# A change to a kernel

A Trainium2 kernel in raw Bass for eight cores. Each change is traced through the code before it is run; then its result is given, and at the end why.

## The inputs

From the reference program:

~~~python
kernel_name = 'mk_adaln_d1_jaxref_1024_30a9f1'
~~~

The reference program's inputs, by name, type and shape, before any split over the cores:

~~~text
L0_attn_x: float32 [8, 4096, 1024]
L0_attn_ln1_w: float32 [1024]
L0_attn_ln1_b: float32 [1024]
L0_attn_q_w: float32 [1024, 1024]
L0_attn_q_b: float32 [1024]
L0_attn_k_w: float32 [1024, 1024]
L0_attn_k_b: float32 [1024]
L0_attn_v_w: float32 [1024, 1024]
L0_attn_v_b: float32 [1024]
L0_attn_o_w: float32 [1024, 1024]
L0_attn_o_b: float32 [1024]
L0_attn_ln2_w: float32 [1024]
L0_attn_ln2_b: float32 [1024]
L0_attn_fc_w: float32 [4096, 1024]
L0_attn_fc_b: float32 [4096]
L0_attn_proj_w: float32 [1024, 4096]
L0_attn_proj_b: float32 [1024]
L0_ffn_w_gate: float32 [4096, 1024]
L0_ffn_w_up: float32 [4096, 1024]
L0_ffn_w_down: float32 [1024, 4096]
L0_c: float32 [8, 1024]
L0_wmod: float32 [1024, 6144]
~~~

## The kernel

This version passes the check below. Parts that the changes do not touch are left out, as marked.

~~~python
import numpy as np
import ml_dtypes
from contextlib import ExitStack
import concourse.bass as bass
import concourse.mybir as mybir
from concourse.bass_utils import run_bass_kernel_spmd
F32 = mybir.dt.float32
BF16 = mybir.dt.bfloat16
FP8 = mybir.dt.float8e4
I32 = mybir.dt.int32
AF = mybir.ActivationFunctionType
ALU = mybir.AluOpType
AX = mybir.AxisListType.X
D = 1024
H = 16
INNER = 4096
KC = D // 128
# ... lines 18 to 20 left out
CX = 256
def build_nc(ttot=TTOT):
    NX = ttot // CX
    NP = NX
    NT = ttot // 128
# ... lines 26 to 47 left out
    scr_w8 = [dscr("scr_g8", [D, INNER], FP8), dscr("scr_u8", [D, INNER], FP8),
# ... lines 49 to 54 left out
    BASE = 16512
# ... lines 56 to 108 left out
    Uw = at("Uw", 0, [128, KC, INNER], FP8, extra=229344 - 32768 - BASE)
# ... lines 110 to 112 left out
    xq = at("xq", 108, [128, D], BF16)
    xqT = [at("xqT%d" % b, 110 + 2 * b, [128, KC, 128], BF16) for b in range(2)]
# ... lines 115 to 130 left out
    ident = sm("ident_s", [128, 128], BF16)
# ... lines 132 to 163 left out
    P = [psal("P%d" % i) for i in range(8)]
    TR = P[3][:, :].bitcast(BF16)
    XB = [P[0], P[1], P[2]]
    SA, SB, NUM, DEN = P[4], P[5], P[6], P[7]
    PB = [P[4], P[5], P[6], P[0], P[1], P[2]]
# ... lines 169 to 179 left out
    xn_out = sem("xn_out")
    tr_mm = sem("tr_mm"); ev_out = sem("ev_out")
# ... lines 182 to 184 left out
    at_ln = sem("at_ln"); at_SA = sem("at_SA"); at_SB = sem("at_SB"); at_mask = sem("at_mask")
    at_den = sem("at_den"); at_nd = sem("at_nd"); at_rec = sem("at_rec"); at_num = sem("at_num")
# ... lines 187 to 195 left out
    ptr_mm = sem("ptr_mm"); pev_out = sem("pev_out")
    fc_mm = sem("fc_mm"); gelu_out = sem("gelu_out")
    pj_mm = sem("pj_mm"); pj_t = sem("pj_t"); pj_g = sem("pj_g"); pj_out = sem("pj_out")
# ... lines 199 to 207 left out
    u_in = [sem("u_in%d" % i) for i in range(4)]
# ... lines 209 to 212 left out
    f_t = sem("f_t"); f_sc = sem("f_sc"); f_q = sem("f_q"); f_xq = sem("f_xq")
    f_xqT = [sem("f_xqT%d" % b) for b in range(2)]
    f_g = sem("f_g"); f_u = sem("f_u"); f_sg = sem("f_sg"); f_p = sem("f_p")
# ... lines 216 to 225 left out
    xuse = []
    xidx = {}
    def xadd(key, rel, val):
        xidx[key] = len(xuse)
        xuse.append((rel, val))
    def slots(c):
        return SLOTS0 if c == 0 else SLOTS
    def slot_number(c, sl):
        return slots(c)[:sl].count(slots(c)[sl])
    for c in range(NX):
        for sl, kind in enumerate(slots(c)):
            n = slot_number(c, sl)
            if kind == "kq":
                xadd(("kq", c, n), kq_act, 16 * c + 2 * n + 2)
            elif kind == "v":
                xadd(("v", c, n), v_out, 4 * c + n + 1)
            elif c >= 2:
                xadd(("o", c - 2, n), o_out, 4 * (c - 2) + n + 1)
# ... lines 244 to 250 stand in the diff
            n = OAFTER.index(u)
            xadd(("o", NX - 2, n), o_out, 4 * (NX - 2) + n + 1)
    for n in range(4):
# ... lines 254 to 269 stand in the diff
        return hb[(c % 4) * 2 + j]
    def x2_stored(c, j):
        return x2_st[2 * (c % 2) + j], 16 * (c // 2 + 1)
    bg = [[] for _ in range(NP)]
    stats = [("stat", w, b) for w in range(3) for b in range(64)]
    tern = [("tern", w, b) for w in range(3) for b in range(64)]
    CT = NP - 2
    CS = (CT + 1) * 7 // 16
    MODC = [CS + 1, CS + 3]
# ... lines 279 to 286 left out
    share(stats, list(range(CS + 1)), [5] + [10] * CS)
    tch = list(range(CS + 1, CT + 1))
    share(tern, tch, [6 if c in MODC else 10 for c in tch])
    bgflat = [st for c in range(NP) for st in bg[c]]
    bgbase = [0]
    for c in range(NP):
        bgbase.append(bgbase[-1] + len(bg[c]))
    nterns = {}
    tcount = 0
    for q, st in enumerate(bgflat):
        if st[0] == "tern":
# ... lines 298 to 301 left out
    for q, st in enumerate(bgflat):
        if st[0] == "mod":
# ... lines 304 to 306 left out
    for q in range(32):
        gsteps.setdefault(1 + q * (CM - 1) // 32, []).append(q)
# ... lines 309 to 327 left out
        elif c in MODC:
# ... lines 329 to 335 left out
    with nc.Block() as block:
        @block.sync
        def _(s):
# ... lines 339 to 399 left out
            for c in range(NX + 1):
# ... lines 401 to 446 left out
                if c > 0:
                    s.wait_ge(at_num, 4 * c)
# ... lines 449 to 477 left out
            def bg_store(q):
                kind, w, b = bgflat[q]
                if kind == "tern":
                    n = nterns[q]
                    s.wait_ge(prep_used, q + 1)
                    s.dma_start(out=bg_block(scr_w8[w], w, b), in_=pf8[n % 4][:]
# ... lines 484 to 492 left out
            def tr_q(i):
                s.wait_ge(f_xq, i + 1)
                if i >= 2:
                    s.wait_ge(f_u, 8 * (i - 1))
                s.dma_start_transpose(out=xqT[i % 2][:], in_=xq[:]).then_inc(f_xqT[i % 2], 16)
            def x1_load(i):
                s.wait_ge(x1_st[i % 2], 16 * (i // 2 + 1))
                if i < 4:
                    last = (2 * NP - 2) % 4
                    s.wait_ge(pj_out, 4 * NP if i in (last, last + 1) else 4 * (NP - 1))
# ... lines 503 to 506 left out
            for c in range(NP):
                parts = bg_parts(c)
                if c > 0 and c + 1 < NP:
# ... lines 510 to 517 left out
                bg_loads(parts[0])
                bg_loads(parts[1])
                if c == NP - 1:
# ... lines 521 to 525 left out
                        s.wait_ge(w8_st[i], 16 * n)
                    for t, r in ((sbt, 0), (cb1, 1), (gbt, 2)):
                        s.dma_start(out=t[:], in_=scr_mod[r:r + 1, :].partition_broadcast(128)
# ... lines 529 to 542 stand in the diff
                        if c == MODC[m] + 1 and pi == 5:
                            s.wait_ge(mod_fix, 17 + m)
                            s.dma_start(out=scr_mod[m:m + 1, :], in_=acc[0:1, :]
                                        ).then_inc(row_st, 16)
                    if pi % 2 == 1:
                        j = (pi - 2) // 2
                        i = 2 * c + j
# ... lines 550 to 557 stand in the diff
                if i > 1:
                    s.wait_ge(f_d, 2 * (i - 1))
                for q in range(4):
# ... lines 561 to 566 left out
            tr_q(1)
            for i in range(NT + 1):
                if i < NT:
                    tr_p4(i)
                if i > 0:
# ... lines 572 to 576 left out
                    if i + 3 < NT:
                        x1_load(i + 3)
                if i + 2 < NT:
                    tr_q(i + 2)
            for i in range(4):
                s.wait_ge(out_st[i], 32 * (NT // 4))
        @block.gpsimd
        def _(g):
# ... lines 585 to 620 left out
            for c in range(-1, NX):
                if c + 1 < NX:
# ... lines 623 to 627 left out
                        i = 2 * (c + 1) + j
                        rstd(ln_ag2, i + 1, mv2[j], va_out, 2 * (2 * (c + 1)) + 2 + j + 1, va[j],
                             rs2[j], ln_rs2)
# ... lines 631 to 636 stand in the diff
                    for j in range(2):
                        rstd(p_ag, j + 1, mv[j], va_out, 4 * NX + j + 1, va[j], rs[j], p_rs)
                if 0 <= c < NX - 4:
# ... lines 640 to 651 left out
            for c in range(1, NP):
# ... lines 653 to 655 left out
            for i in range(NT):
                rstd(f_ag, i + 1, mv[0], va_out, 4 * NX + 2 * NP + i + 1, va[0], rs[0], f_rs)
        @block.tensor
        def _(t):
            t.wait_ge(silu_done, 1)
            mb = [P[0], P[1], P[2], P[4]]
            for kc in range(KC):
                t.wait_ge(wm_in[kc % 3], 16 * (kc // 3 + 1))
                for n in range(4):
                    mm = t.matmul(out=mb[n][:], lhsT=siluc[:, kc:kc + 1].broadcast_to((128, 128)),
                                  rhs=wm[kc % 3][:, 512 * n:512 * (n + 1)],
                                  start=(kc == 0), stop=(kc == KC - 1))
                mm.then_inc(wm_used, 1)
            def tr_half(src, r):
                for kc in range(4 * r, 4 * r + 4):
                    o = (kc % 4) * CX
                    for j in range(2):
                        mm = t.transpose(out=TR[:, o + 128 * j:o + 128 * j + 128],
                                         in_=src[j][:, 128 * kc:128 * (kc + 1)],
                                         identity=ident[:])
                return mm
            def tr_x(c, r):
                if r == 0:
                    t.wait_ge(xn_out, 2 * c + 2)
                if 8 * c + 4 * r > 0:
                    t.wait_ge(ev_out, 8 * c + 4 * r)
                tr_half(xn, r).then_inc(tr_mm, 1)
            def tr_p(c, r):
                if r == 0:
                    t.wait_ge(xn2_out, 2 * c + 2)
                if c == 0 and r == 0:
                    t.wait_ge(ev_out, 8 * NX)
                else:
                    t.wait_ge(pev_out, 8 * c + 4 * r)
                tr_half(xn2, r).then_inc(ptr_mm, 1)
            def xbank(kind, c, i):
                u = xidx[(kind, c, i)]
                if u >= 3:
                    rel, val = xuse[u - 3]
                    t.wait_ge(rel, val)
                return XB[u % 3]
            def attn_S(a):
                c, st = a // 4, a % 4
                if st == 0:
                    t.wait_ge(kd_in, 64 * (c + 1))
                    t.wait_ge(qd_in, 64 * (c + 1))
                if a > 0:
                    t.wait_ge(at_mask, 2 * a)
                for gi in range(4):
                    g = 4 * st + gi
                    for th, bank, done in ((0, SA, at_SA), (1, SB, at_SB)):
                        mm = t.matmul(out=bank[:, 128 * gi:128 * (gi + 1)],
                                      lhsT=Kd[64 * th:64 * th + 64, g::16],
                                      rhs=Qd[64 * th:64 * th + 64, g::16],
                                      start=True, stop=True)
                        if gi == 3:
                            mm.then_inc(done, 1)
            def attn_ND(a):
                c, st = a // 4, a % 4
                t.wait_ge(at_mask, 2 * a + 2)
                if a > 4 * (NX - 1):
                    t.wait_ge(at_rec, a)
                elif a > 0:
                    t.wait_ge(at_ln, a)
                s0, s1 = Sm
                t.matmul(out=DEN[0:64, :], lhsT=ones64[:], rhs=s0[:], start=True, stop=True)
                t.matmul(out=DEN[64:128, :], lhsT=ones64[:], rhs=s1[:], start=True, stop=True
                         ).then_inc(at_den, 1)
                if st == 0:
                    t.wait_ge(vg_in, 32 * (c + 1))
                if a > 0:
                    t.wait_ge(at_num, a)
                for gi in range(4):
                    for th, smx in ((0, s0), (1, s1)):
                        mm = t.matmul(out=NUM[64 * th:64 * th + 64, 128 * gi:128 * (gi + 1)],
                                      lhsT=Vg[:, 16 * th + 4 * st + gi, :],
                                      rhs=smx[:, 128 * gi:128 * (gi + 1)], start=True, stop=True)
                mm.then_inc(at_nd, 1)
# ... lines 734 to 738 left out
            def o_use(c, n):
                bank = xbank("o", c, n)
                if n == 0:
                    t.wait_ge(am_in[c % 2], 64 * (c // 2 + 1))
                j, hf = n // 2, n % 2
                for kc in range(KC):
                    mm = t.matmul(out=bank[:], lhsT=amid[c % 2][:, kc, 128 * j:128 * (j + 1)],
                                  rhs=Wo[:, kc, 512 * hf:512 * (hf + 1)],
                                  start=(kc == 0), stop=(kc == KC - 1))
                mm.then_inc(o_mm, 1)
            def fc_use(c, u, bank):
                xt = xn2T[c % 2]
                for b in range(2):
                    oc = FCORD[2 * u + b]
# ... lines 753 to 760 left out
                    for kc in range(KC):
                        mm = t.matmul(out=bank[:, CX * b:CX * b + CX],
                                      lhsT=Wt[:, kc, f0:f0 + 128], rhs=xt[:, kc, :],
                                      start=(kc == 0), stop=(kc == KC - 1))
# ... lines 765 to 771 stand in the diff
                    n = slot_number(c, sl)
                    if c > 0:
                        a0 = 4 * (c - 1)
                        if sl in NAT:
                            attn_ND(a0 + NAT.index(sl))
                        if sl in SAT:
                            attn_S(a0 + SAT.index(sl))
                    if kind == "kq":
# ... lines 780 to 783 left out
                        Wt = Wk if n < 4 else Wq
                        bank = xbank("kq", c, n)
# ... lines 786 to 791 stand in the diff
                                              stop=(kc == KC - 1))
                            mm.then_inc(kq_mm, 1)
                    elif kind == "v":
                        if c == 0 and n == 0:
                            t.wait_ge(wv_in, 16)
                        bank = xbank("v", c, n)
                        j, hf = n // 2, n % 2
                        for kc in range(KC):
                            mm = t.matmul(out=bank[:], lhsT=xt[:, kc, 128 * j:128 * (j + 1)],
                                          rhs=Wv[:, kc, 512 * hf:512 * (hf + 1)],
                                          start=(kc == 0), stop=(kc == KC - 1))
                        mm.then_inc(v_mm, 1)
                    elif c >= 2:
                        o_use(c - 2, n)
                    back = sl - len(slots(c))
                    if c == 0 and back in (-3, -1):
                        tr_x(1, (back + 3) // 2)
                    elif c > 0 and sl in (11, 13):
                        if c + 1 < NX:
                            tr_x(c + 1, (sl - 11) // 2)
                        else:
                            tr_p(0, (sl - 11) // 2)
                if c == CM:
                    t.wait_ge(gx_step, 32)
                    for n in range(4):
                        bank = xbank("m", 0, n)
                        t.matmul(out=bank[:], lhsT=onecol[:].broadcast_to((128, 128)),
                                 rhs=gacc[n // 2][:, 512 * (n % 2):512 * (n % 2) + 512],
                                 start=True, stop=True).then_inc(mod_mm, 1)
# ... lines 821 to 838 stand in the diff
                t.wait_ge(rel, val)
                return PB[w % 6]
            def pj_mms(c, u, bank, kcs, first, last):
                j, n = u // 2, u % 2
                for kc in kcs:
                    mm = t.matmul(out=bank[:], lhsT=hid[:, (kc + 16) % 32, 128 * j:128 * (j + 1)],
                                  rhs=PJ[:, kc, 512 * n:512 * (n + 1)],
# ... lines 846 to 856 stand in the diff
                            tr_p(1, u // 2)
            for c in range(1, NP):
# ... lines 859 to 865 stand in the diff
                for u in range(4):
                    for m in range(2):
                        if c == MODC[m] + 1 and u % 2 == 0:
# ... lines 869 to 872 left out
                            t.matmul(out=P[7][:], lhsT=onecol[:].broadcast_to((128, 128)),
                                     rhs=acc[:, 256 * u:256 * u + 512], start=True, stop=True
                                     ).then_inc(mod_mm, 1)
                    bank = pbank("p", c, u)
                    if u == 0:
                        for q in range(8):
# ... lines 879 to 900 stand in the diff
                            mm = t.matmul(out=GB[n % 2][:], lhsT=xqT[i % 2][:, kc, :],
                                          rhs=Gw[:, kc, 512 * n:512 * (n + 1)],
                                          start=(kc == 0), stop=(kc == KC - 1))
                        mm.then_inc(f_g, 1)
                        if k >= 2:
                            t.wait_ge(f_p, k - 1)
                        for kc in range(KC):
                            mm = t.matmul(out=UB[n % 2][:], lhsT=xqT[i % 2][:, kc, :],
                                          rhs=Uw[:, kc, 512 * n:512 * (n + 1)],
                                          start=(kc == 0), stop=(kc == KC - 1))
                        mm.then_inc(f_u, 1)
                if i > 0:
                    if i == 1:
                        t.wait_ge(d_in, 16)
                    for n in range(2):
                        if i > 1:
                            t.wait_ge(f_o, 2 * (i - 2) + n + 1)
                        bank = P[5 + n]
                        for kc in range(32):
                            if n == 0 and kc % 8 == 0:
                                t.wait_ge(f_pT[kc // 8], 16 * i)
                            mm = t.matmul(out=bank[:], lhsT=pT[(i - 1) % 2][:, kc, :],
                                          rhs=Dw[:, kc, 512 * n:512 * (n + 1)],
                                          start=(kc == 0), stop=(kc == 31))
                        mm.then_inc(f_d, 1)
        @block.vector
        def _(v):
# ... lines 928 to 932 left out
            def ln_stats(i):
                c, j = i // 2, i % 2
                v.wait_ge(x_in[j], 16 * (c + 1))
                if c > 0:
                    v.wait_ge(ln_ag2, 2 * (c - 1) + j + 1)
                v.bn_stats(out=sts[j][:, 0, :], in_=xr[j][:, 0:512])
                v.bn_stats(out=sts[j][:, 1, :], in_=xr[j][:, 512:1024]).then_inc(ln_st, 1)
            def ln_aggr(i):
# ... lines 941 to 946 left out
            def ln_center(i):
# ... lines 948 to 951 left out
                v.scalar_tensor_tensor(out=hbt(c, j)[:], in0=xr[j][:], scalar=mv[j][:, 0:1],
                                       in1=g1[:], op0=ALU.subtract, op1=ALU.mult
                                       ).then_inc(ln_t, 1)
            def ln_scale(i):
# ... lines 956 to 958 left out
                v.scalar_tensor_tensor(out=hbt(c, j)[:], in0=hbt(c, j)[:], scalar=rs[j][:],
                                       in1=sa[:], op0=ALU.mult, op1=ALU.add).then_inc(ln_h, 1)
            def ln_stats2(i):
# ... lines 962 to 965 left out
            def ln_aggr2(i):
                j = i % 2
                v.wait_ge(ln_st2, i + 1)
                if i >= 2:
                    v.wait_ge(ln_nb, i - 1)
                v.bn_aggr(out=mv2[j][:], in_=sts[j][:]).then_inc(ln_ag2, 1)
            def ln_nbias(i):
                j = i % 2
                v.wait_ge(ln_rs2, i + 1)
                if i >= 2:
                    v.wait_ge(xn_out, i - 1)
                v.scalar_tensor_tensor(out=nb[j][:], in0=mv2[j][:, 0:1], scalar=-1.0,
                                       in1=rs2[j][:], op0=ALU.mult, op1=ALU.mult
# ... lines 979 to 1002 left out
            def p_nbias(i):
                j = i % 2
                v.wait_ge(p_rs, i + 1)
                if i >= 2:
                    v.wait_ge(xn2_out, i - 1)
                else:
                    v.wait_ge(xn_out, 2 * NX)
# ... lines 1010 to 1015 stand in the diff
                ln_aggr(i)
            v.wait_ge(wm_used, KC)
            for n, b in enumerate((P[2], P[4])):
# ... lines 1019 to 1021 left out
            ln_center(0)
            for n, b in enumerate((P[0], P[1])):
                v.tensor_copy(out=sa[:, 512 * n:512 * (n + 1)], in_=b[:]).then_inc(mod_out, 1)
            v.wait_ge(mod_out, 4)
            ln_scale(0)
            ln_center(1)
            ln_stats2(0)
            ln_aggr2(0)
            ln_scale(1)
            ln_nbias(0)
# ... lines 1032 to 1039 stand in the diff
                j, n = i // 2, i % 2
                v.wait_ge(v_mm, 4 * c + i + 1)
                if c > 0 and i % 2 == 0:
# ... lines 1043 to 1046 left out
            def elu(c, k):
                U = 8 * c + k
                st = Kst if k < 4 else Qst
# ... lines 1050 to 1055 left out
                v.scalar_tensor_tensor(
                    out=st[:, kk:kk + 2, :].rearrange("p a t -> p (a t)"),
                    in0=Eb[U % 2][:], scalar=1.0, in1=Rb[U % 2][:],
                    op0=ALU.min, op1=ALU.add).then_inc(kq_out, 1)
            def masks(a):
# ... lines 1061 to 1063 left out
                v.tensor_tensor(out=Sm[0][:], in0=SA[:], in1=mask[:], op=ALU.mult
                                ).then_inc(at_mask, 1)
                v.wait_ge(at_SB, a + 1)
                v.tensor_tensor(out=Sm[1][:], in0=SB[:], in1=mask[:], op=ALU.mult
                                ).then_inc(at_mask, 1)
            def quotient(a):
                c, st = a // 4, a % 4
                if c == NX - 1:
                    v.wait_ge(at_den, a + 1)
                    if a >= 1:
                        v.wait_ge(at_num, a)
                    v.reciprocal(out=rec[:], in_=DEN[:]).then_inc(at_rec, 1)
                v.wait_ge(at_nd, a + 1)
                v.wait_ge(at_rec, a + 1)
                if st == 0 and c > 0:
                    v.wait_ge(am_in[(c - 1) % 2], 64 * ((c - 1) // 2 + 1))
                v.tensor_tensor(
                    out=amidB[:, :, :].rearrange("p h (t g) -> p (h t) g", g=16)[
                        :, :, 4 * st:4 * st + 4],
                    in0=NUM[:, :].rearrange("p (g k) -> p k g", g=4),
                    in1=rec[:, :].rearrange("p (g k) -> p k g", g=4),
                    op=ALU.mult).then_inc(at_num, 1)
            def o_evac(c, i):
                j, n = i // 2, i % 2
                v.wait_ge(o_mm, 4 * c + i + 1)
                if i % 2 == 0:
                    v.wait_ge(xn_out, 2 * c + j + 1)
                hh = hbt(c, j)[:, 512 * n:512 * (n + 1)]
                v.tensor_tensor(out=hh, in0=XB[xidx[("o", c, i)] % 3][:], in1=hh, op=ALU.add
                                ).then_inc(o_out, 1)
            def ga_step(q):
# ... lines 1095 to 1097 left out
                if q % 16 < 2:
                    v.tensor_scalar(out=dst, in0=gring[q % 4][:], scalar1=siluc[:, 0:1],
                                    scalar2=None, op0=ALU.mult).then_inc(gx_step, 1)
                else:
                    v.wait_ge(gx_step, q - 1)
                    v.scalar_tensor_tensor(out=dst, in0=gring[q % 4][:],
                                           scalar=siluc[:, kc:kc + 1], in1=dst, op0=ALU.mult,
                                           op1=ALU.add).then_inc(gx_step, 1)
            def signed(dst, f0):
                for hf in range(2):
                    hs = slice(512 * hf, 512 * (hf + 1))
                    v.scalar_tensor_tensor(out=gsc[0][:], in0=dst[:, hs], scalar=-1.0,
                                           in1=dst[:, hs], op0=ALU.mult, op1=ALU.max
                                           ).then_inc(mod_fix, 1)
                    v.tensor_scalar(out=gsc[1][:], in0=dst[:, hs], scalar1=0.0, scalar2=2.0,
                                    op0=ALU.is_ge, op1=ALU.mult).then_inc(mod_fix, 1)
# ... lines 1114 to 1116 left out
                    v.wait_ge(mod_fix, f0 + 4 * hf + 3)
                    v.scalar_tensor_tensor(out=dst[:, hs], in0=gsc[1][:], scalar=-1.0,
                                           in1=gsc[0][:], op0=ALU.add, op1=ALU.mult
# ... lines 1120 to 1138 stand in the diff
                if nxt:
                    ln_center(i0)
                v_evac(c, 0)
                elu(c, 1)
                if nxt:
                    ln_center(i1)
                    ln_scale(i0)
                elu(c, 2)
                if att:
                    masks(a0)
                if nxt:
                    ln_scale(i1)
                if o2:
                    o_evac(c - 2, 0)
                if nxt:
                    ln_stats2(i0)
                v_evac(c, 1)
                if nxt:
                    ln_stats2(i1)
                if att:
                    masks(a0 + 1)
                    quotient(a0)
# ... lines 1161 to 1164 left out
                if nxt:
                    ln_aggr2(i0)
                    ln_aggr2(i1)
                if o2:
                    o_evac(c - 2, 1)
# ... lines 1170 to 1176 stand in the diff
                    masks(a0 + 2)
                elu(c, 4)
                if att:
                    quotient(a0 + 1)
# ... lines 1181 to 1185 left out
                if o2:
                    o_evac(c - 2, 2)
                if att:
                    masks(a0 + 3)
                    quotient(a0 + 2)
# ... lines 1191 to 1194 left out
                if c + 2 < NX:
                    ln_stats(2 * (c + 2))
                if att:
                    quotient(a0 + 3)
                if o2:
                    o_evac(c - 2, 3)
                if c + 2 < NX:
                    ln_stats(2 * (c + 2) + 1)
                if c == CM:
                    for n in range(4):
                        v.wait_ge(mod_mm, n + 1)
                        v.tensor_copy(out=gacc[n // 2][:, 512 * (n % 2):512 * (n % 2) + 512],
                                      in_=XB[xidx[("m", 0, n)] % 3][:]).then_inc(mod_ev, 1)
                    v.wait_ge(mod_ev, 4)
# ... lines 1209 to 1220 stand in the diff
                p_obias(i)
            for i in range(2, 4):
# ... lines 1223 to 1225 left out
            for i in range(2, 4):
                p_nbias(i)
            def bg_step(q):
                kind, w, b = bgflat[q]
                v.wait_ge(prep_in[q % 3], 16 * (q // 3 + 1))
                src = prep[q % 3]
                if kind == "mod":
                    kc, hf = b // 2, b % 2
                    k = 16 * (w - 1) + b
                    dst = acc[:, 512 * hf:512 * (hf + 1)]
                    if b < 2:
                        if w > 1:
                            v.wait_ge(mod_mm, 2 * w + 2)
                            v.wait_ge(row_st, 16 * w + 16)
                        v.tensor_scalar(out=dst, in0=src[:], scalar1=siluc[:, 0:1], scalar2=None,
                                        op0=ALU.mult).then_inc(acc_step, 1)
                    else:
                        v.wait_ge(acc_step, k - 1)
                        v.scalar_tensor_tensor(out=dst, in0=src[:], scalar=siluc[:, kc:kc + 1],
                                               in1=dst, op0=ALU.mult, op1=ALU.add
                                               ).then_inc(acc_step, 1)
                    v.wait_ge(acc_step, k + 1)
                    v.sem_inc(prep_used, 1)
                elif kind == "stat":
                    v.tensor_reduce(out=psums[:, 64 * w + b:64 * w + b + 1], in_=src[:], axis=AX,
                                    op=ALU.add, apply_absolute_value=True).then_inc(prep_used, 1)
                else:
                    n = nterns[q]
                    si = src[:, :].bitcast(I32)
                    v.tensor_scalar(out=si, in0=src[:], scalar1=rw[:, w:w + 1], scalar2=None,
                                    op0=ALU.mult).then_inc(prep_int, 1)
                    v.wait_ge(prep_int, n + 1)
                    if n >= 4:
                        v.wait_ge(w8_st[n % 4], 16 * (n // 4))
                    v.tensor_scalar(out=pf8[n % 4][:], in0=si, scalar1=1.0, scalar2=-1.0,
                                    op0=ALU.min, op1=ALU.max, saturate=False
                                    ).then_inc(prep_used, 1)
# ... lines 1263 to 1268 left out
            def pj_evac(c, u):
                j, n = u // 2, u % 2
# ... lines 1271 to 1277 stand in the diff
                v.tensor_tensor(out=xs, in0=bank[:], in1=xs, op=ALU.add).then_inc(pj_t, 1)
                if k == 0:
                    v.wait_ge(rows_in, 32)
                v.wait_ge(pj_t, k + 1)
                v.tensor_tensor(out=xs, in0=xs, in1=gat[:, hs], op=ALU.mult).then_inc(pj_g, 1)
# ... lines 1283 to 1286 left out
            def mod_finish(m, hf):
                v.wait_ge(mod_mm, 2 * m + 3 + hf)
                v.tensor_scalar(out=acc[:, 512 * hf:512 * (hf + 1)], in0=P[7][:],
# ... lines 1290 to 1294 left out
            def f_ln(i):
# ... lines 1296 to 1300 left out
                else:
                    v.wait_ge(p_ag, 2 * NP)
# ... lines 1303 to 1307 left out
                else:
                    v.wait_ge(p_nb, 2 * NP)
                v.bn_aggr(out=mv[0][:], in_=sts[0][:]).then_inc(f_ag, 1)
                v.wait_ge(f_ag, i + 1)
                if i > 0:
                    v.wait_ge(f_xq, i)
                else:
                    v.wait_ge(fb_in, 48)
                    v.wait_ge(ptr_mm, 2 * NP)
                v.scalar_tensor_tensor(out=h2[:], in0=xs[:], scalar=mv[0][:, 0:1], in1=cb1[:],
                                       op0=ALU.subtract, op1=ALU.mult).then_inc(f_t, 1)
            def f_ln2(i):
# ... lines 1320 to 1322 left out
                v.scalar_tensor_tensor(out=h2[:], in0=h2[:], scalar=rs[0][:], in1=sbt[:],
                                       op0=ALU.mult, op1=ALU.add).then_inc(f_t, 1)
# ... lines 1325 to 1332 left out
                v.tensor_scalar(out=gs[b][:], in0=fm_[:], scalar1=mw[:, 0:1], scalar2=1.0 / 127.0,
                                op0=ALU.mult, op1=ALU.mult).then_inc(f_sc, 1)
                v.tensor_scalar(out=us[b][:], in0=fm_[:], scalar1=mw[:, 1:2], scalar2=1.0 / 127.0,
                                op0=ALU.mult, op1=ALU.mult).then_inc(f_sc, 1)
                v.wait_ge(f_sc, 6 * i + 3)
                v.tensor_scalar(out=fs_[:], in0=fr_[:], scalar1=127.0, scalar2=None, op0=ALU.mult
                                ).then_inc(f_sc, 1)
                v.wait_ge(f_sc, 6 * i + 6)
                v.tensor_scalar(out=h2[:], in0=h2[:], scalar1=fs_[:], scalar2=MAGIC,
                                op0=ALU.mult, op1=ALU.add).then_inc(f_q, 1)
            for c in range(NP):
                parts = bg_parts(c)
                i0, i1 = 2 * (c + 1), 2 * (c + 1) + 1
                nxt = c + 1 < NP
# ... lines 1347 to 1349 left out
                else:
                    if nxt:
                        p_obias(i0)
                        p_obias(i1)
                        p_stats(i0)
# ... lines 1355 to 1360 stand in the diff
                                        scalar2=1e-5, op0=ALU.mult, op1=ALU.max
                                        ).then_inc(sum_step, 1)
# ... lines 1363 to 1375 stand in the diff
                for u in range(4):
                    for m in range(2):
# ... lines 1378 to 1380 left out
                    for q in parts[2 + u]:
                        bg_step(q)
                    if c == NP - 1 and u == 0:
                        f_ln(0)
                    if c == NP - 1 and u == 1:
                        f_ln2(0)
                if c == CS:
# ... lines 1388 to 1390 left out
            def p_block(i, n):
# ... lines 1392 to 1394 left out
                if n == 0 and i > 0:
                    v.wait_ge(f_pq, 4 * i)
# ... lines 1397 to 1403 stand in the diff
                if n == 0 and i > 0:
                    v.wait_ge(f_M, 6 * (i - 1) + 1)
                v.tensor_reduce(out=pmx[:, n:n + 1], in_=pb_[:, 512 * n:512 * (n + 1)], axis=AX,
                                op=ALU.max, apply_absolute_value=True).then_inc(f_mx, 1)
            def p_scale(i):
# ... lines 1409 to 1412 left out
                v.tensor_scalar(out=pM[:], in0=pM[:], scalar1=us[b][:], scalar2=1e-5,
                                op0=ALU.mult, op1=ALU.max).then_inc(f_M, 1)
# ... lines 1415 to 1418 left out
                v.tensor_scalar(out=sc[b][:], in0=pM[:], scalar1=mw[:, 2:3], scalar2=1.0 / 127.0,
                                op0=ALU.mult, op1=ALU.mult).then_inc(f_M, 1)
                v.wait_ge(f_M, 6 * i + 3)
                v.tensor_scalar(out=pfac[:], in0=pr_[:], scalar1=us[b][:], scalar2=127.0,
                                op0=ALU.mult, op1=ALU.mult).then_inc(f_M, 2)
                v.wait_ge(f_M, 6 * i + 6)
            def p_round(i, q):
                pp = pb_[:, 1024 * q:1024 * (q + 1)]
                v.tensor_scalar(out=pp, in0=pp, scalar1=pfac[:], scalar2=MAGIC,
                                op0=ALU.mult, op1=ALU.add).then_inc(f_pr, 1)
            def d_evac(i, n):
# ... lines 1430 to 1434 left out
                else:
                    v.wait_ge(pev_out, 8 * NP)
                v.wait_ge(f_d, k + 1)
                v.scalar_tensor_tensor(out=yb[:], in0=P[5 + n][:], scalar=sc[i % 2][:],
                                       in1=gbt[:, hs], op0=ALU.mult, op1=ALU.mult
# ... lines 1440 to 1443 left out
            for i in range(NT + 1):
                if i < NT:
                    for n in range(8):
                        p_block(i, n)
                        p_max(i, n)
                        if i + 1 < NT:
                            if n == 2:
                                f_ln(i + 1)
                            elif n == 4:
# ... lines 1453 to 1460 left out
        def _(a):
# ... lines 1462 to 1465 left out
            def xn_tile(i):
# ... lines 1467 to 1470 left out
                a.activation(out=xn[j][:], in_=hbt(c, j)[:], func=AF.Identity, bias=nb[j][:],
                             scale=rs2[j][:]).then_inc(xn_out, 1)
            def xn2_tile(i):
# ... lines 1474 to 1476 left out
                if c > 0:
                    a.wait_ge(ptr_mm, 2 * c)
# ... lines 1479 to 1482 left out
            def evac(c, kc):
                o = (kc % 4) * CX
                a.wait_ge(tr_mm, 2 * c + kc // 4 + 1)
                a.activation(out=xnT[c % 2][:, kc, :], in_=TR[:, o:o + CX], func=AF.Identity,
                             bias=ln1b[:, kc:kc + 1], scale=ln1w[:, kc:kc + 1]
                             ).then_inc(ev_out, 1)
            def evac_p(c, kc):
                o = (kc % 4) * CX
                a.wait_ge(ptr_mm, 2 * c + kc // 4 + 1)
                a.activation(out=xn2T[c % 2][:, kc, :], in_=TR[:, o:o + CX], func=AF.Identity,
                             bias=ln2b[:, kc:kc + 1], scale=ln2w[:, kc:kc + 1]
                             ).then_inc(pev_out, 1)
            def recip(m):
                a.wait_ge(at_den, m + 1)
                if m >= 1:
                    a.wait_ge(at_num, m)
                a.activation(out=rec[:], in_=DEN[:], func=AF.Ln).then_inc(at_ln, 1)
                a.wait_ge(at_ln, m + 1)
                a.activation(out=rec[:], in_=rec[:], func=AF.Exp, scale=-1.0).then_inc(at_rec, 1)
            def exp_relu(c, k):
                U = 8 * c + k
                bank = XB[xidx[("kq", c, k)] % 3]
# ... lines 1505 to 1526 left out
            for c in range(NX):
                a0 = 4 * (c - 1)
# ... lines 1529 to 1531 left out
                if c > 0:
                    recip(a0)
                exp_relu(c, 3)
                if c > 0:
                    recip(a0 + 1)
# ... lines 1537 to 1544 left out
                if c > 0:
                    recip(a0 + 2)
# ... lines 1547 to 1550 left out
                if c > 0:
                    recip(a0 + 3)
            a.preload_act_table_set("gelu_and_others")
            for c in range(NP):
                for u in range(16):
                    if c == 0:
                        bank = XB[xidx[("f", 0, u)] % 3]
                    else:
                        bank = PB[pidx[("f", c, u)] % 6]
                    a.wait_ge(fc_mm, 32 * c + 2 * u + 2)
# ... lines 1561 to 1563 left out
                    for b in range(2):
                        oc = FCORD[2 * u + b]
                        a.activation(out=hid[:, (oc + 16) % 32, :], in_=bank[:, CX * b:CX * b + CX],
                                     func=AF.Gelu, bias=fcb[:, oc:oc + 1]).then_inc(gelu_out, 1)
                if c + 1 < NP:
                    xn2_tile(2 * (c + 1))
                    xn2_tile(2 * (c + 1) + 1)
                    for kc in range(KC):
# ... lines 1572 to 1583 stand in the diff
                for n in range(8):
                    k = 8 * i + n
                    a.wait_ge(f_g, k + 1)
                    if k >= 2:
                        a.wait_ge(f_p, k - 1)
                    else:
                        a.wait_ge(pj_out, 4 * NP)
                    a.activation(out=sg[k % 2][:], in_=(P[0], P[1])[n % 2][:], func=AF.Silu,
                                 scale=gs[i % 2][:]).then_inc(f_sg, 1)
                    if n == 6 and i + 1 < NT:
                        xq_tile(i + 1)
                for q in range(4):
# ... lines 1596 to 1598 left out
                    a.activation(out=pqb[:, 1024 * q:1024 * (q + 1)],
                                 in_=pb_[:, 1024 * q:1024 * (q + 1)], func=AF.Identity,
# ... lines 1601 to 1603 left out
def _host_inputs(inputs, b, ttot):
# ... lines 1605 to 1613 left out
    return {
# ... lines 1615 to 1628 left out
        "mask": mask, "ident": np.eye(128, dtype=ml_dtypes.bfloat16),
# ... lines 1630 to 1638 left out
~~~

## The check

Each version is built for the chip and then run in the instruction-level simulator with its race detector on. The run must end, and the outputs must be finite and agree with the reference within bounds. A version can fail by a data race, a semaphore race, a deadlock, NaN or inf, wrong values, a read of memory that it has not written, or a refusal by the build. The simulator fills memory that was never written with NaN and refuses most reads of bytes that still belong to an earlier tile.

## Change 1, to the kernel above

~~~diff
--- before.py
+++ after.py
@@ -244,7 +244,7 @@
         if c == CM:
             for n in range(4):
                 xadd(("m", 0, n), mod_ev, n + 1)
-    OAFTER = (3, 6, 9, 11)
+    OAFTER = (4, 6, 8, 10)
     for u in range(16):
         xadd(("f", 0, u), gelu_out, 2 * u + 2)
         if u in OAFTER:
@@ -254,16 +254,17 @@
         xadd(("o", NX - 1, n), o_out, 4 * (NX - 1) + n + 1)
     puse = []
     pidx = {}
-    for c in range(NP):
-        if c > 0:
-            for u in range(16):
-                pidx[("f", c, u)] = len(puse)
-                puse.append((gelu_out, 32 * c + 2 * u + 2))
+    P0B = [P[4], P[5], P[6], P[7]]
+    p0free = [(at_mask, 8 * NX), (at_mask, 8 * NX), (at_num, 4 * NX), (at_rec, 4 * NX)]
+    for c in range(1, NP):
+        for u in range(16):
+            pidx[("f", c, u)] = len(puse)
+            puse.append((gelu_out, 32 * c + 2 * u + 2))
         for u in range(4):
             pidx[("p", c, u)] = len(puse)
             puse.append((pj_t, 4 * c + u + 1))
     xlast = [max(u for u in range(len(xuse)) if u % 3 == b) for b in range(3)]
-    pfirst = [(at_mask, 8 * NX), (at_mask, 8 * NX), (at_num, 4 * NX)] + [xuse[u] for u in xlast]
+    pfirst = [(pj_t, u + 1) for u in range(3)] + [xuse[u] for u in xlast]
     FCORD = list(range(16)) + list(range(24, 32)) + list(range(16, 24))
     PJPART = (0, 2, 3, 1)
     def hbt(c, j):
@@ -529,14 +530,16 @@
                                     ).then_inc(fb_in, 16)
                     x1_load(0)
                     x1_load(1)
+                    s.wait_ge(fc_mm, 32 * (NP - 1) + 16)
+                    for i in range(4):
+                        s.dma_start(out=Uw[:, :, 1024 * i:1024 * (i + 1)],
+                                    in_=scr_w8[1][:, 1024 * i:1024 * (i + 1)].rearrange(
+                                        "(k p) m -> p k m", p=128)).then_inc(u_in[i], 16)
                     s.wait_ge(fc_mm, 32 * NP)
                     for i in range(4):
                         s.dma_start(out=Gw[:, :, 1024 * i:1024 * (i + 1)],
                                     in_=scr_w8[0][:, 1024 * i:1024 * (i + 1)].rearrange(
                                         "(k p) m -> p k m", p=128)).then_inc(g_in[i], 16)
-                        s.dma_start(out=Uw[:, :, 1024 * i:1024 * (i + 1)],
-                                    in_=scr_w8[1][:, 1024 * i:1024 * (i + 1)].rearrange(
-                                        "(k p) m -> p k m", p=128)).then_inc(u_in[i], 16)
                 for pi in range(2, 6):
                     bg_loads(parts[pi])
                     for m in range(2):
@@ -550,8 +553,6 @@
                         s.wait_ge(pj_out, 4 * c + 2 * j + 2)
                         s.dma_start(out=scr_x1[128 * i:128 * (i + 1), :], in_=xp[j][:]
                                     ).then_inc(x1_st[j], 16)
-                        if c == NP - 1 and j == 0:
-                            tr_q(0)
             s.dma_start(out=Dw[:], in_=scr_w8[2].rearrange("(k p) m -> p k m", p=128)
                         ).then_inc(d_in, 16)
             def tr_p4(i):
@@ -631,6 +632,7 @@
                     if c < 0:
                         g.wait_ge(wk_in, 16)
                         w_load(Wq, "qT", wq_in)
+                    if c == 0:
                         g.wait_ge(wq_in, 16)
                         w_load(Wo, "oT", wo_in)
                 else:
@@ -765,7 +767,7 @@
                     mm.then_inc(fc_mm, 1)
             for c in range(NX):
                 xt = xnT[c % 2]
-                t.wait_ge(ev_out, 8 * c + 8)
+                t.wait_ge(ev_out, 8 * c + 4)
                 if c == 2:
                     t.wait_ge(wo_in, 16)
                 for sl, kind in enumerate(slots(c)):
@@ -786,6 +788,8 @@
                         for b in range(2):
                             fb = 2 * (n % 4) + b
                             for kc in range(KC):
+                                if sl == 0 and b == 0 and kc == 4:
+                                    t.wait_ge(ev_out, 8 * c + 8)
                                 mm = t.matmul(out=bank[:, CX * b:CX * b + CX],
                                               lhsT=Wt[:, kc, 128 * fb:128 * (fb + 1)],
                                               rhs=xt[:, kc, :], start=(kc == 0),
@@ -821,18 +825,13 @@
             t.wait_ge(pev_out, 8)
             for u in range(16):
                 a0 = 4 * (NX - 1)
-                if u == 0:
-                    attn_S(a0)
-                elif u in (3, 6, 9):
-                    attn_ND(a0 + u // 3 - 1)
-                    attn_S(a0 + u // 3)
-                elif u == 12:
-                    attn_ND(a0 + 3)
+                if u in (7, 9, 11, 13):
+                    attn_ND(a0 + (u - 7) // 2)
+                if u in (5, 7, 9, 11):
+                    attn_S(a0 + (u - 5) // 2)
                 fc_use(0, u, xbank("f", 0, u))
                 if u in OAFTER:
                     o_use(NX - 2, OAFTER.index(u))
-            for n in range(4):
-                o_use(NX - 1, n)
             def pbank(kind, c, i):
                 w = pidx[(kind, c, i)]
                 rel, val = puse[w - 6] if w >= 6 else pfirst[w]
@@ -846,11 +845,15 @@
                                   start=(kc == first), stop=(kc == last))
                 return mm
             t.wait_ge(gelu_out, 32)
-            banks = [pbank("p", 0, u) for u in range(4)]
             for k, r in enumerate(PJPART):
                 t.wait_ge(pj_in[r], 16)
+                if k == 1:
+                    for n in range(4):
+                        o_use(NX - 1, n)
                 for u in range(4):
-                    mm = pj_mms(0, u, banks[u], range(8 * r, 8 * r + 8), 0, 15)
+                    if k == 0:
+                        t.wait_ge(*p0free[u])
+                    mm = pj_mms(0, u, P0B[u], range(8 * r, 8 * r + 8), 0, 15)
                     if k == 3:
                         mm.then_inc(pj_mm, 1)
                         if u in (0, 2):
@@ -859,7 +862,7 @@
                 t.wait_ge(pev_out, 8 * c + 8)
                 for u in range(16):
                     fc_use(c, u, pbank("f", c, u))
-                    if c == CS + 1 and u == 4:
+                    if c == CS + 1 and u == 9:
                         t.wait_ge(sum_step, 1)
                         t.matmul(out=P[7][:, 0:3], lhsT=onecol[:].broadcast_to((128, 128)),
                                  rhs=ptot[:], start=True, stop=True).then_inc(sum_mm, 1)
@@ -879,22 +882,35 @@
                             t.wait_ge(gelu_out, 32 * c + 4 * q + 4)
                             mm = pj_mms(c, u, bank, FCORD[4 * q:4 * q + 4], FCORD[0], FCORD[31])
                     else:
-                        mm = pj_mms(c, u, bank, FCORD, FCORD[0], FCORD[31])
+                        if c == NP - 1 and u == 3:
+                            pj_mms(c, u, bank, FCORD[:24], FCORD[0], FCORD[31])
+                            t.wait_ge(f_xq, 1)
+                            for kc in range(KC):
+                                tr = t.transpose(out=TR[:, 128 * kc:128 * (kc + 1)],
+                                                 in_=xq[:, 128 * kc:128 * (kc + 1)],
+                                                 identity=ident[:])
+                            tr.then_inc(ptr_mm, 1)
+                            mm = pj_mms(c, u, bank, FCORD[24:], FCORD[0], FCORD[31])
+                        else:
+                            mm = pj_mms(c, u, bank, FCORD, FCORD[0], FCORD[31])
                     mm.then_inc(pj_mm, 1)
                     if u < 2 and c + 1 < NP:
                         tr_p(c + 1, u)
             GB = [P[0], P[1]]
-            UB = [P[2], P[4]]
-            t.wait_ge(pj_t, 4 * NP)
+            UB = [P[4], P[2]]
             for i in range(NT + 1):
-                if i < NT:
-                    t.wait_ge(f_xqT[i % 2], 16 * (i // 2 + 1))
+                if i == 0:
+                    t.wait_ge(pev_out, 8 * NP + 1)
+                elif i < NT:
+                    t.wait_ge(f_xqT[i % 2], 16 * ((i + 1) // 2))
                 for n in range(8):
                     k = 8 * i + n
                     if i < NT:
                         if i == 0 and n % 2 == 0:
                             t.wait_ge(g_in[n // 2], 16)
                             t.wait_ge(u_in[n // 2], 16)
+                        if i == 0 and n < 2:
+                            t.wait_ge(pj_t, 4 * NP - 2 + 2 * n)
                         if k >= 2:
                             t.wait_ge(f_sg, k - 1)
                         for kc in range(KC):
@@ -1010,6 +1026,12 @@
                 v.scalar_tensor_tensor(out=nb[j][:], in0=mv[j][:, 0:1], scalar=-1.0,
                                        in1=rs[j][:], op0=ALU.mult, op1=ALU.mult
                                        ).then_inc(p_nb, 1)
+            def ln_chunk(c):
+                i0, i1 = 2 * c, 2 * c + 1
+                for step in (ln_stats, ln_aggr, ln_center, ln_scale, ln_stats2, ln_aggr2,
+                             ln_nbias):
+                    step(i0)
+                    step(i1)
             for i in range(2):
                 ln_stats(i)
             for i in range(2):
@@ -1032,8 +1054,7 @@
             ln_stats2(1)
             ln_aggr2(1)
             ln_nbias(1)
-            for i in range(2, 4):
-                ln_stats(i)
+            ln_chunk(1)
             v.wait_ge(consts_in, 16 * NCONST)
             v.wait_ge(vbob_in, 16)
             def v_evac(c, i):
@@ -1120,19 +1141,19 @@
                                            ).then_inc(mod_fix, 1)
                     v.wait_ge(mod_fix, f0 + 4 * hf + 4)
             for c in range(NX):
-                nxt = c + 1 < NX
+                nxt = 0 < c < NX - 1
                 att = c > 0
                 o2 = c >= 2
                 a0 = 4 * (c - 1)
                 i0, i1 = 2 * (c + 1), 2 * (c + 1) + 1
-                if not nxt:
+                if c == NX - 1:
                     p_obias(0)
                     p_obias(1)
                     p_stats(0)
                     p_stats(1)
                     p_aggr(0)
                     p_aggr(1)
-                else:
+                elif nxt:
                     ln_aggr(i0)
                     ln_aggr(i1)
                 elu(c, 0)
@@ -1170,7 +1191,7 @@
                 if nxt:
                     ln_nbias(i0)
                     ln_nbias(i1)
-                else:
+                elif c > 0:
                     p_nbias(0)
                     p_nbias(1)
                 if att:
@@ -1209,12 +1230,15 @@
                     signed(gacc[0], 0)
                     signed(gacc[1], 8)
             a0 = 4 * (NX - 1)
+            o_evac(NX - 2, 0)
             masks(a0)
+            o_evac(NX - 2, 1)
             for st in range(4):
                 quotient(a0 + st)
                 if st < 3:
                     masks(a0 + st + 1)
-                o_evac(NX - 2, st)
+                if st < 2:
+                    o_evac(NX - 2, st + 2)
             for i in range(4):
                 o_evac(NX - 1, i)
             for i in range(2, 4):
@@ -1271,7 +1295,7 @@
                 k = 4 * c + u
                 i = 2 * c + j
                 hs = slice(512 * n, 512 * (n + 1))
-                bank = PB[pidx[("p", c, u)] % 6]
+                bank = PB[pidx[("p", c, u)] % 6] if c > 0 else P0B[u]
                 xs = x2r[i % 4][:, hs]
                 v.wait_ge(x2pb, i + 1)
                 v.wait_ge(pj_mm, k + 1)
@@ -1355,6 +1379,13 @@
                         p_stats(i1)
                         p_aggr(i0)
                         p_aggr(i1)
+                    for q in parts[0]:
+                        bg_step(q)
+                    if nxt:
+                        p_nbias(i0)
+                        p_nbias(i1)
+                    for q in parts[1]:
+                        bg_step(q)
                     if c == CS + 1:
                         v.wait_ge(sum_mm, 1)
                         v.tensor_scalar(out=mw[:], in0=P[7][:, 0:3], scalar1=1.0 / float(D * INNER),
@@ -1363,13 +1394,6 @@
                         v.wait_ge(sum_step, 2)
                         v.reciprocal(out=rw[:], in_=mw[:]).then_inc(sum_step, 1)
                         v.wait_ge(sum_step, 3)
-                    for q in parts[0]:
-                        bg_step(q)
-                    if nxt:
-                        p_nbias(i0)
-                        p_nbias(i1)
-                    for q in parts[1]:
-                        bg_step(q)
                 if nxt:
                     x2_pb(i0)
                     x2_pb(i1)
@@ -1397,7 +1421,7 @@
                 if k == 0:
                     v.wait_ge(pj_mm, 4 * NP)
                 v.tensor_tensor(out=pb_[:, 512 * n:512 * (n + 1)], in0=sg[k % 2][:],
-                                in1=(P[2], P[4])[n % 2][:], op=ALU.mult).then_inc(f_p, 1)
+                                in1=(P[4], P[2])[n % 2][:], op=ALU.mult).then_inc(f_p, 1)
             def p_max(i, n):
                 k = 8 * i + n
                 v.wait_ge(f_p, k + 1)
@@ -1572,12 +1596,17 @@
                         evac_p(c + 1, kc)
             def xq_tile(i):
                 a.wait_ge(f_q, i + 1)
-                if i > 0:
-                    a.wait_ge(f_xqT[(i - 1) % 2], 16 * ((i - 1) // 2 + 1))
+                if i == 1:
+                    a.wait_ge(ptr_mm, 2 * NP + 1)
+                elif i > 0:
+                    a.wait_ge(f_xqT[(i - 1) % 2], 16 * (i // 2))
                 a.activation(out=xq[:], in_=h2[:], func=AF.Identity, bias=nmag[:]
                              ).then_inc(f_xq, 1)
             a.preload_act_table_set("silu_and_others")
             xq_tile(0)
+            a.wait_ge(ptr_mm, 2 * NP + 1)
+            a.activation(out=xqT[0][:, :, :].rearrange("p k t -> p (k t)"), in_=TR[:],
+                         func=AF.Identity).then_inc(pev_out, 1)
             for j in range(2):
                 a.wait_ge(x1_st[j], 16 * NP)
             for i in range(NT):
~~~

### Trace

1. Hunks in order.
- `OAFTER` becomes (4, 6, 8, 10): order of `xuse`, banks P0..P2.
- `puse` loses its c=0 entries. `P0B` = P4..P7, `p0free` and a new `pfirst` are added.
- `Uw` load moves ahead of `Gw`, at `fc_mm` 32*(NP-1)+16.
- `tr_q(0)` is removed from the sync queue.
- `Wo` load moves to gpsimd trip c=0.
- `ev_out` wait is split 8c+4 / 8c+8.
- Final attention chunk moves to u=5..13; `o_use(NX-1)` moves into the projection loop.
- Sum matmul on P7 moves to u==9; DVE runs parts 0 and 1 before `rw`.
- PE transposes `xq` into TR (P3); ACT copies to `xqT[0]`; `f_xqT` counts change; `UB` is swapped.
- DVE: `ln_chunk(1)`, guards, `o_evac` order.

2. XB rotation. PE now runs f0..f4, o0, f5, f6, o1, f7, f8, o2, f9, f10, o3, f11..f15. The `xadd` loop adds each o right after its f, so indices agree. The `o_use(NX-1)` entries still come last, and no XB use lies between f15 and them, since `pj_mms(0,...)` now uses `P0B`.

3. Can PE and DVE block each other here? DVE order: o_evac0, masks0, o_evac1, quotient0, masks1, o_evac2, quotient1, masks2, o_evac3, quotient2, masks3, quotient3. Their PE sources: o0 after u4, S0 at u5, o1 after u6, ND0 and S1 at u7, o2 after u8, ND1 and S2 at u9, o3 after u10, ND2 and S3 at u11, ND3 at u13. DVE follows that order exactly. Bank waits: o1 (offset 8) needs o0 (offset 5), evacuated first. o2 (11) needs o1, behind masks0 from u5. o3 (14) needs o2, behind quotient0 and masks1 from u7. f13 (17) needs o3, behind quotient1 and masks2 from u9. No cycle among the printed lines.

4. `P0B`. P4 and P5 are SA and SB; the last masks raise `at_mask` to 8*NX. P6 is NUM, last read at `at_num` 4*NX. P7 is DEN, last read by the reciprocal that brings `at_rec` to 4*NX. Each bank is waited on at k==0 before its start matmul. ND3 is issued at u13, before this loop, so the waits can be met. `pj_evac` reads `P0B[u]` for c=0.

5. c=1 banks. w=0,1,2 are P4, P5, P6 and wait `pj_t` 1, 2, 3, the evacuations of those same banks. w=3,4,5 wait the last XB users. P7 has no pfirst entry; its next writer is the sum matmul at c=CS+1, and PE has by then waited later `pj_t` values, so the u=3 read is finished.

6. `o_use(NX-1)` inside k==1: PE first waits `pj_in[0]` and `pj_in[2]`. Could those loads wait for the o matmuls, for example because a part overlays Wo? The issuing lines are left out. PJPART puts part 1 last, and part 1 is waited on only after the o matmuls, which is consistent with that part being the dependent one. No printed line shows a cycle; this stays an exposed point.

7. `Uw`. It is 8*4096 = 32768 bytes per partition. After 16 increments of chunk NP-1, u=0..7 are finished, oc 0..15, because `FCORD` starts with 0..15. Sixteen bf16 blocks occupy 8*2048*2 = 32768 bytes, the same size. That matches `Uw` lying over the first half of the FC weights; the placement is left out. The w8 stores are waited on earlier, `s.wait_ge(w8_st[i], 16 * n)`, and terns end at CT = NP-2.

8. Wo: PE's `wo_in` wait at c==2 remains, and gpsimd issues the load in trip 0. `rstd` for chunk 1 precedes it and is fed by `ln_chunk(1)`.

9. `ev_out` split. Slot 0 of chunk c reads kc 0..3 after 8c+4 and waits for 8c+8 before kc 4. This holds only if slot 0 is "kq". SLOTS is left out, but `elu(c, 0)` precedes `v_evac(c, 0)` on DVE, which fits. ACT evacuates in kc order. Later users follow the wait on PE.

10. `ln_chunk(1)`. `ln_stats(2)` needs `ln_ag2` 1, `ln_aggr2(2)` needs `ln_nb` 1, and `ln_nbias(3)` needs `xn_out` 2; all come from chunk 0, whose nbias is issued before. gpsimd trip 0 supplies the rstd. In the main loop, c=0 skips everything, c=1..NX-2 handles chunks 2..NX-1, and c=NX-1 runs the p path, with `elif c > 0` reached only there. `ln_stats(4)` at the end of c=0 waits `ln_ag2` 3, already produced. No step is run twice or missing.

11. Sum at u==9. DVE now does parts[0] and parts[1] of c=CS+1 before `rw` is written. Terns read `rw[:, w:w+1]`, and tern chunks start at CS+1. Is a tern in those parts? CS+1 is MODC[0], where 16 mod steps are also placed, and `elif c in MODC:` gives such chunks their own branch in left-out lines. Weights 6 of 72 give 16 terns, so about 32 steps there. If mods come first, even an equal split into six puts only mods in the first two parts. Mods read `siluc` and `acc`, not `rw`. The order itself is left out. PE's `sum_step` 1 comes from c=CS, so u==9 can pass.

12. New transpose. TR is 1024 bf16 columns, 8*128 fits. PE waited `pev_out` 8*NP at the start of NP-1, so the last TR reads are done. Input, identity and output are bf16. The PSUM page of the Trainium skill says a `first_mm` clears only its own bank, so the open group on the u=3 bank survives. The split group starts at FCORD[0] and stops at FCORD[31]. `f_xq` 1 needs `f_ln2(0)`, at DVE u==1, which needs `pj_mm` only for earlier u; PE reaches u==3 after these. ACT runs `xq_tile(0)` before waiting `ptr_mm` 2*NP+1. No cycle. The ACT output has 1024 columns on both sides.

13. Counts. `f_xqT[0]` first rises for i=2. PE waits for i=1,2,3,4: 16, 16, 32, 32, which match tr_q 1..4. `xq_tile(1)` waits for the transpose's read; i=2,3,4,5 wait 16, 16, 32, 32 for tr_q 1..4. `tr_q(2)` waits `f_u` 8 before overwriting `xqT[0]`. `pev_out` 8*NP+1 covers the ACT write before PE reads.

14. Final FFN banks. p(NP-1, u) has index 20(NP-2)+16+u, or 2*NP+u mod 6. TTOT is left out; with NP=16, u=0..3 are P6, P0, P1, P2. At n=0 PE writes P0 and P4 after `pj_t` 4*NP-2, which covers u=1 on P0; P4 was last read by gelu. At n=1 it writes P1 and P2 after 4*NP. The new `UB` order is right for NP=16. For NP=8, P4 would hold u=2 and race; the pairing of waits and swap points to 16. `p_block` reads (P4, P2) accordingly.

15. Forecast. No printed line yields a fault. The riskiest new access is the PE write to P0 and P4 at i=0, closed by `t.wait_ge(pj_t, 4 * NP - 2 + 2 * n)` with NP=16. Remaining doubt rests on left-out placements: the PJ loads against `o_use(NX-1)`, `Uw` against the FC halves, and the mod-first order of the parts. Passing is the likelier result; a deadlock or race in those places is the alternative.

Verdict before the run: it passes the check (chance of passing: 70 in 100).

### Result

The version failed with a data race.

~~~text
RaceCondition: Single-core race (core 0)
WRITE(rs2_0_170) without proper synchronization with prior op READ(rs2_0_170) which is Activation instruction #2, but this WRITE is only synchronized with Activation instructions through #1.
Prior Instruction I-29925 : ACT Activation out=[dt.bfloat16@xn0_61_set:[[1024, 128], [1, 1024]]] in=[dt.float32@hb0_65_set:[[1024, 128], [1, 1024]], dt.float32@nb0_172_set:[[1, 128], [1, 1]], dt.float32@rs2_0_170_set:[[1, 128], [1, 1]], 0] func=ActivationFunctionType.Identity  update:S[xn_out]++1
Current Instruction I-2939 :  PL TensorTensor out=[dt.float32@rs2_0_170_set:[[1, 128], [1, 1]]] in=[dt.float32@va0_166_set:[[1, 128], [1, 1]], dt.float32@halfc_158_set:[[1, 128], [1, 1]]] op=AluOpType.pow  update:S[ln_rs2]++1
~~~

## Trying a fix

The current instruction is Pool's pow, which writes `rs2[0]` and raises `ln_rs2`; the prior one is ACT's `xn_tile(0)`, which reads `rs2[0]` as its scale and raises `xn_out`. So the write is `rstd` for tile 2. It is fed by `ln_aggr2(2)`, whose printed waits are `ln_st2` 3 and `ln_nb` 1: DVE has read the old value, ACT need not have. Before the change tile 2's `ln_aggr2` followed `elu(0, 0)`, likely ordered behind ACT's normalised tiles. `ln_chunk(1)` now runs it before any `elu`, and `ln_nbias` waits for `xn_out` only afterwards. Tile 3 has the same gap on `rs2[1]`. The repair can put `xn_out` i-1 before `ln_ag2` i+1. `ln_aggr2` covers both tiles; a Pool wait before `rstd` would also do, but holds Pool's queue.

~~~diff
--- before.py
+++ after.py
@@ -985,4 +985,5 @@
                 if i >= 2:
                     v.wait_ge(ln_nb, i - 1)
+                    v.wait_ge(xn_out, i - 1)
                 v.bn_aggr(out=mv2[j][:], in_=sts[j][:]).then_inc(ln_ag2, 1)
             def ln_nbias(i):
~~~

`ln_ag2` i+1 now comes after ACT's tile i-2, and `rstd` takes `ln_ag2` i+1 before it writes `rs2[j]`. No count changes. Tiles 0 and 1 need their own nbias results, issued before `ln_chunk(1)`, and `ln_nbias` already waits for the same `xn_out` values, so a new deadlock is unlikely. The larger doubt is a second fault hidden so far: the Wo or `Uw` placement, the order of background parts, or the final banks. Chance of passing: 70 in 100.

The patched version passed the check.

The run confirms that `xn_out` before `ln_ag2` closes the race; it was not run on a chip. It cures the fault at both tiles, since `ln_aggr2` serves `rs2[0]` and `rs2[1]`. Nothing of the change is undone; `ln_aggr2` now waits where only `ln_nbias` did. The try's "likely ordered behind ACT's normalised tiles" and its account of what tiles 0 and 1 need rest partly on left-out lines. No hunk is proven alone.

## Why change 1 failed

A count carries only the reads ordered before it: `ln_nb` answers for VectorE's read of the factor, not for the activation's. The rule comes from the code and the message; the Trainium skill's architecture page says the engines synchronize only through semaphores. Before the change `v_evac(0, 0)` came first, and its product needed `ev_out` 8, hence the finished activations. On a chip an early overwrite would scale rows by another tile's factor; how often is not run.

The trace in hindsight. Step 10 went wrong: "all come from chunk 0, whose nbias is issued before." It tested whether each wait could be met, and never asked who still reads `rs2[0]` when Pool rewrites it. `a.activation(out=xn[j][:], ... scale=rs2[j][:])` and the position of `v.wait_ge(xn_out, i - 1)` in `ln_nbias`, behind `ln_rs2`, show the gap before any run. Step 15's "No printed line yields a fault" is false for the same reason: it put the remaining doubt in left-out placements, while the waits that decide this race are printed.

Step 14's "NP=16" was assumed, not derived. Its bank formula makes the new `pj_t` wait and `UB` swap fit that residue; the patched version keeps those lines and passes, so they are not the fault. Step 11's order of background steps likewise passes in the patched version.

To carry over. When a stage is moved earlier, list every reader on other engines of each buffer it rewrites, including per-partition scale and bias operands, and find the wait that precedes the write, not one placed after it; the consumer work formerly in between may have been the only protection.
